# A change to a kernel

A Trainium2 kernel in raw Bass. Each change is traced through the code before it is run; then its result is given, and at the end why.

## The inputs

From the reference program:

~~~python
kernel_name = 'mk_perceiver_d1_seqx_r4_761e1c'
~~~

The reference program's inputs, by name, type and shape:

~~~text
x: float32 [2, 256, 256]
ctx_1024: float32 [2, 4096, 256]
L0_xattn_w_q: float32 [256, 256]
L0_xattn_w_kv: float32 [256, 32]
L0_xattn_w_concat: float32 [256, 256]
L0_attn_W_qkv: float32 [256, 3072]
L0_attn_b_qkv: float32 [3072]
L0_attn_W_out: float32 [1024, 256]
L0_attn_b_out: float32 [256]
L0_ffn_gate_w: float32 [16, 256]
L0_ffn_gate_bias: float32 [16]
L0_ffn_Wg: float32 [16, 128, 256]
L0_ffn_Wu: float32 [16, 128, 256]
L0_ffn_Wd: float32 [16, 256, 128]
L0_ffn_Ws_g: float32 [256, 256]
L0_ffn_Ws_u: float32 [256, 256]
L0_ffn_Ws_d: float32 [256, 256]
~~~

## The kernel

This version passes the check below. Parts that the changes do not touch are left out, as marked.

~~~python
from contextlib import ExitStack
import numpy as np
import concourse.bass as bass
from concourse import mybir
ALU = mybir.AluOpType
ACT = mybir.ActivationFunctionType
AX = mybir.AxisListType.X
F32 = mybir.dt.float32
BF16 = mybir.dt.bfloat16
I32 = mybir.dt.int32
F32R = mybir.dt.float32r
P = 128
B, L, D = 2, 256, 256
S = 4096
T = B * L // P
KD = D // P
XH, XD = 16, 16
KT = S // P
CW = 512
NCH = XH * L // CW
NBLK = CW // P
QUADS = KT // 4
VW = 32
# ... lines 24 to 29 left out
E, I = 16, 128
# ... lines 31 to 33 left out
RU, RD, RG, RH = 6, 4, 3, 3
SPLIT_UP = {3: 0, 5: 1, 7: 2, 9: 3, 11: 4, 12: 5}
SPLIT_DOWN = {5: 0, 7: 1, 9: 2}
AHEAD_D = len(SPLIT_DOWN)
EPS = 1e-5
RSQRT_MAGIC = float(0x5F3759DF)
# ... lines 40 to 47 stand in the diff
def parts_to(c, part):
    return sum(len(max_parts(i)) for i in range(c)) + part + 1
PRO = [("xT", 0), ("kv", 0, 0), ("qT", 0, 0), ("ks", 0, 0), ("ks", 0, 1), ("qs", 0), ("max", 0, 0, 0), ("max", 0, 1, 0),
       ("ks", 0, 2), ("ks", 0, 3), ("max", 0, 2, 0), ("max", 0, 3, 0), ("max", 0, 0, 1), ("kv", 0, 1), ("max", 0, 1, 1),
       ("max", 0, 2, 1), ("ks", 0, 4), ("ks", 0, 5), ("max", 0, 3, 1), ("max", 0, 0, 2), ("ks", 0, 6), ("ks", 0, 7),
       ("max", 0, 1, 2), ("max", 0, 2, 2), ("v", 0, 0), ("max", 0, 3, 2), ("qT", 1, 0), ("max", 0, 0, 3),
# ... lines 54 to 56 left out
LATER = {(0, 11): ("kv", 1, 0), (1, 11): ("v", 1, 0), (2, 11): ("kv", 1, 1), (3, 11): ("v", 1, 1)}
NCHUNK = B * NCH
K_ROWS = (0, 48, 64, 112), (16, 80)
Q_ROWS = (0, 16, 64, 80), (48, 112)
def placed():
    at = {where: [what] for where, what in LATER.items()}
# ... lines 63 to 73 left out
def turns():
    exp_turn, max_turn = {}, {}
    for what in PRO:
        ring = max_turn if what[0] == "max" else exp_turn
# ... lines 78 to 85 stand in the diff
            if s % 2 == 0 and pair_at(g, s):
                max_turn[("max", *pair_at(g, s))] = len(max_turn)
# ... lines 88 to 94 stand in the diff
CYCLE_OF = {pb: n for n, pb in enumerate(CYCLES)}
LAST_OF = [max(n for n, (p, b) in enumerate(CYCLES) if b == batch) for batch in range(B)]
def fills():
    at = {1: [("q", 1), ("v", 0, 2), ("k", 1), ("v", 0, 3)]}
    for n in range(2, NCYC - 6):
        at[n] = [("k" if n % 2 else "q", n // 2 + 1)]
# ... lines 101 to 112 left out
class Chain:
    def __init__(self, eng, sem):
        self.eng, self.sem, self.n, self.extra = eng, sem, 0, 0
# ... lines 116 to 121 left out
    def step(self, ins):
        self.n += 1
        ins.then_inc(self.sem, 1)
        self.eng.wait_ge(self.sem, self.extra + self.n)
def build(nc, x, ctxT, w_q, w_kv, w_cat, w_qk, w_v, b_qkv, w_out, b_out, gate_wT, gate_b, w_up, w_down, out):
    with ExitStack() as stack:
        def sb(name, shape, dt=F32):
            return stack.enter_context(nc.sbuf_tensor(name, shape, dt))
        def sem(name):
            return stack.enter_context(nc.semaphore(name))
        bank = [stack.enter_context(nc.psum_tensor(f"bank{i}", [P, 512], F32)) for i in range(4)]
        pairS = [stack.enter_context(nc.psum_tensor(f"pairS{i}", [P, 1024], F32)) for i in range(2)]
# ... lines 134 to 144 stand in the diff
        xn = sb("xn", [P, T, D])
        xnT = sb("xnT", [P, KD, B * L])
        st6 = sb("st6", [P, T, 6])
        mv = sb("mv", [P, T, 2])
        rv = sb("rv", [P, T])
        ry = sb("ry", [P, T])
# ... lines 151 to 157 stand in the diff
        sden = sb("sden", [P, 4, 2])
        srd = sb("srd", [P, 4, 2])
        bqkv = sb("bqkv", [P, 3, NPAIR])
        bq8 = sb("bq8", [P, NPAIR])
        bo2 = sb("bo2", [1, 2, D])
# ... lines 163 to 166 left out
        PT = Pb[:].rearrange("p a (c k) -> p (a c) k", k=512)
# ... lines 168 to 171 left out
        with ExitStack() as cross:
            def xb(name, shape, dt=F32):
                return cross.enter_context(nc.sbuf_tensor(name, shape, dt))
            identr = xb("identr", [P, P], F32R)
            ctx = [xb(f"ctx{i}", [P, KD, S // 2]) for i in range(2)]
            wq = xb("wq", [P, KD, D])
            wkv = xb("wkv", [P, KD, 2 * XD])
            kvh, kvl = xb("kvh", [P, 2, 512], F32R), xb("kvl", [P, 2, 512], F32R)
            qh, ql = xb("qh", [P, KD, B * L], F32R), xb("ql", [P, KD, B * L], F32R)
            pickK = [xb(f"pickK{i}", [P, 4, P], F32R) for i in range(2)]
# ... lines 182 to 187 stand in the diff
            mxp = xb("mxp", [P, 2 * NBLK, NPAIR_K])
# ... lines 189 to 195 stand in the diff
        wVh, wVl = ([sb(f"{name}{i}", [P, KD * VG], F32R) for i in range(2)] for name in ("wVh", "wVl"))
        xh, xl = sb("xh", [P, KD, B * L], F32R), sb("xl", [P, KD, B * L], F32R)
        wAh, wAl = ([sb(f"{name}{i}", [P, AQ], F32R) for i in range(2)] for name in ("wAh", "wAl"))
        qb = [sb(f"qb{i}", [P, B * L]) for i in range(3)]
        vn = [sb(f"vn{i}", [P, T, VG]) for i in range(2)]
# ... lines 201 to 209 left out
        x_in, wq_in, wkv_in = sem("x_in"), sem("wq_in"), sem("wkv_in")
        late_in = sem("late_in")
        ctx_in = [[sem(f"ctx_in{b}{s}") for s in range(2)] for b in range(B)]
        x1_in = sem("x1_in")
        exp_filled, exp_free = sem("exp_filled"), sem("exp_free")
        max_filled, max_free = sem("max_filled"), sem("max_free")
        low_done, pick_done = sem("low_done"), sem("pick_done")
        plain_done, plain_in = sem("plain_done"), sem("plain_in")
        ks_in, qs_in, rows_in = ([sem(f"{n}_in{i}") for i in range(2)] for n in ("ks", "qs", "rows"))
        mneg_ready, dve_const = sem("mneg_ready"), sem("dve_const")
        wA_in, wV_in = ([sem(f"{n}_in{i}") for i in range(2)] for n in ("wA", "wV"))
        wO_in = [sem(f"wO_in{i}") for i in range(3)]
        wU_in = [sem(f"wU_in{i}") for i in range(RU)]
        wD_in = [sem(f"wD_in{i}") for i in range(RD)]
        out_done = sem("out_done")
        v_init, bq_done = sem("v_init"), sem("bq_done")
        ident_done, const_done = sem("ident_done"), sem("const_done")
        dve_chain, pool_chain = sem("dve_chain"), sem("pool_chain")
# ... lines 228 to 233 stand in the diff
        q_moved, k_moved, v_moved = sem("q_moved"), sem("k_moved"), sem("v_moved")
        s_ps, s_max, s_exp, s_rcp, s_norm = sem("s_ps"), sem("s_max"), sem("s_exp"), sem("s_rcp"), sem("s_norm")
        pT_ps, pT_done, av_ps, aT_done, ao_ps = sem("pT_ps"), sem("pT_done"), sem("av_ps"), sem("aT_done"), sem("ao_ps")
        wO_used = sem("wO_used")
        gate_ps, cw_done, gate_exp = sem("gate_ps"), sem("cw_done"), sem("gate_exp")
        xh_done, xl_done = sem("xh_done"), sem("xl_done")
        wA_hi, wA_lo, wV_hi, wV_lo = sem("wA_hi"), sem("wA_lo"), sem("wV_hi"), sem("wV_lo")
        wU_hi, wU_lo, wD_hi, wD_lo, hT_hi, hT_lo = (sem(n) for n in ("wU_hi", "wU_lo", "wD_hi", "wD_lo",
                                                                     "hT_hi", "hT_lo"))
        up_ps, sil_done, hT_done, down_ps, down_read = (sem("up_ps"), sem("sil_done"), sem("hT_done"),
                                                        sem("down_ps"), sem("down_read"))
# ... lines 245 to 248 left out
        def _(sp):
            sp.dma_start(xs[:, 0:2, :], x_dram[:, 0:2, :]).then_inc(x_in, 16)
            sp.dma_start(wkv[:], w_kv.rearrange("(k p) n -> p k n", p=P)).then_inc(wkv_in, 16)
            sp.dma_start(wq[:], w_q.rearrange("(k p) n -> p k n", p=P)).then_inc(wq_in, 16)
            def load_ctx(b, s):
                sp.dma_start(ctx[s][:], ctxT[b].rearrange("(k p) s -> p k s", p=P)[
                    :, :, s * S // 2:(s + 1) * S // 2]).then_inc(ctx_in[b][s], 16)
            load_ctx(0, 0)
            sp.dma_start(xs[:, 2:4, :], x_dram[:, 2:4, :]).then_inc(x1_in, 16)
            load_ctx(0, 1)
# ... lines 259 to 289 stand in the diff
                    for blk in blocks:
                        at = c * CW + blk * P
                        for n in range(2):
                            sp.dma_start(qparts[32 + n:33 + n, at:at + P].bitcast(F32),
                                         mcols[c % 2][:, n, blk:blk + 1].bitcast(F32)).then_inc(rows_in[c % 2], 16)
            def q_parts(m, b):
                sp.wait_ge(exp_free, EXP_TURN["qT", m, b] + 1)
                sp.wait_ge(low_done, HALVED.index(("qT", m, b)) + 1)
            sp.wait_ge(exp_filled, EXP_TURN["kv", 0, 0] + 1)
            load_ctx(1, 0)
            sp.wait_ge(plain_done, 1)
            place_plain()
            q_parts(0, 0)
# ... lines 303 to 308 stand in the diff
            sp.dma_start(gwT[:], gate_wT.rearrange("(k p) n -> p k n", p=P)).then_inc(late_in, 16)
            def load(buf, src, n, landed):
                row = src[n] if isinstance(n, int) else src[bass.ds(n, 1)].rearrange("o p n -> (o p) n")
                sp.dma_start(buf[:], row).then_inc(landed, 16)
# ... lines 313 to 315 left out
                load(wO[i], w_out, i, wO_in[i])
            sp.dma_start(bqkv[:], b_qkv).then_inc(late_in, 16)
            for j in range(2):
# ... lines 319 to 336 stand in the diff
            def load_up(e):
                if e >= RU:
                    sp.wait_ge(wU_lo, e - RU + 1)
                load(wU[e % RU], w_up, e, wU_in[e % RU])
            def load_down(e):
                if e >= RD:
                    sp.wait_ge(wD_lo, e - RD + 1)
                load(wD[e % RD], w_down, e, wD_in[e % RD])
            for p in range(2, NPAIR):
                sp.wait_ge(wA_lo, p - 1)
# ... lines 347 to 361 left out
            for b in range(B):
                sp.wait_ge(down_read, 2 * (NE - 2) + 1 + b)
                tiles = slice(2 * b, 2 * b + 2)
                sp.dma_start(out_dram[:, tiles, :], xs[:, tiles, :]).then_inc(out_done, 16)
            sp.wait_ge(out_done, 32)
        @block.gpsimd
        def _(pool):
            ch = Chain(pool, pool_chain)
            TT, CP = nc.gpsimd.tensor_tensor, nc.gpsimd.tensor_copy
# ... lines 371 to 377 left out
            for m, n, at in ((pickK[0], 4, K_ROWS[0]), (pickK[1], 4, K_ROWS[1]),
                             (pickQ[0], 8, Q_ROWS[0]), (pickQ[1], 8, Q_ROWS[1])):
                src = ident[:].rearrange("p (j c) -> p j c", j=n)[:, :, 0:XD]
# ... lines 381 to 394 stand in the diff
                    pool.wait_ge(mneg_ready, parts_to(c, part))
                    if c in BY_DMA:
                        hi, lo = (mcols[c % 2][:, n, of] for n in range(2))
# ... lines 398 to 400 left out
                    else:
                        hi, lo = mparts[c % 2][:, :, 32:98:64], mparts[c % 2][:, :, 33:98:64]
                        least = mneg[:, c % 2, :].unsqueeze(2).broadcast_to([P, NBLK, 2])
                        if c >= 2 and c - 2 not in BY_DMA:
# ... lines 405 to 410 stand in the diff
            def low_values(g):
                pool.wait_ge(wV_hi, g + 1)
                TT(wVl[g][:], wV[g][:], wVh[g][:].bitcast(F32), ALU.subtract).then_inc(wV_lo, 1)
            def normalize(u):
                pool.wait_ge(s_rcp, u + 1)
                w = sp_[:, u % 4, :].rearrange("p (h k) -> p h k", h=2)
                TT(w, w, srd[:, u % 4, :].unsqueeze(2).broadcast_to([P, 2, L]), ALU.mult).then_inc(s_norm, 1)
            def low_up(e):
                pool.wait_ge(wU_hi, e + 1)
                TT(wUl[e % RU][:], wU[e % RU][:], wUh[e % RU][:].bitcast(F32), ALU.subtract).then_inc(wU_lo, 1)
            def low_down(e):
                pool.wait_ge(wD_hi, e + 1)
                TT(wDl[e % RD][:], wD[e % RD][:], wDh[e % RD][:].bitcast(F32), ALU.subtract).then_inc(wD_lo, 1)
# ... lines 424 to 453 left out
        def _(pe):
            mm, tr = nc.tensor.matmul, nc.tensor.transpose
            def batch_T(src, b, dst):
                for k in range(KD):
                    for t in range(2):
                        last = tr(dst[:, k * L + t * P:k * L + (t + 1) * P],
                                  src[:, 2 * b + t, k * P:(k + 1) * P], ident[:])
                return last
            def norm_batch_T(n, b, dst):
                pe.wait_ge(ln_done, n)
                batch_T(xn, b, dst).then_inc(xnT_ps, 1)
            known, placed_already = [0, 0], set()
            def placed(what):
                if what[0] == "ks":
                    landed, n = ks_in[what[2] // 4], 24
# ... lines 469 to 475 stand in the diff
                    placed_already.add((landed, n))
                    pe.wait_ge(landed, 16 * n)
            def have(what):
                if what not in EXP_TURN:
                    return placed(what)
                if EXP_TURN[what] + 1 > known[0]:
                    known[0] = EXP_TURN[what] + 1
                    pe.wait_ge(exp_free, known[0])
                if what in HALVED and HALVED.index(what) + 1 > known[1]:
                    known[1] = HALVED.index(what) + 1
                    pe.wait_ge(low_done, known[1])
            def exp_bank(what):
                n = EXP_TURN[what]
                if n >= 3:
                    have(AT_TURN[n - 3])
                return EXP[n % 3]
            def last_bank(s):
# ... lines 493 to 499 stand in the diff
            def max_bank(what):
                n = MAX_TURN[what]
                if n >= 2:
                    pe.wait_ge(max_free, n - 1)
                return pairS[n % 2]
            def x_T(b):
                dst = exp_bank(("xT", b))
                pe.wait_ge(ln_done, b + 1)
                batch_T(xn, b, dst).then_inc(exp_filled, 1)
            def q_T(m, b):
# ... lines 510 to 514 left out
                for k in range(KD):
                    last = mm(dst[:, 0:L], wq[:, k, m * P:(m + 1) * P], xnT[:, k, b * L:(b + 1) * L],
                              start=(k == 0), stop=(k == KD - 1))
                last.then_inc(exp_filled, 1)
            def kv_proj(b, s):
# ... lines 520 to 523 left out
                for k in range(KD):
                    for j in range(4):
                        last = mm(dst[32 * j:32 * j + 32, :], wkv[:, k, :],
                                  ctx[s][:, k, j * 512:(j + 1) * 512],
                                  start=(k == 0), stop=(k == KD - 1))
                last.then_inc(exp_filled, 1)
            def k_rows(b, t):
# ... lines 531 to 535 left out
                mm(dst[:], pickK[1][:, j, :], kvl[:, n % 2, :], start=False, stop=True).then_inc(exp_filled, 1)
            def v_rows_of(b, s):
                dst, n = exp_bank(("v", b, s)), 2 * b + s
                have(("kv", b, s))
                for t in range(4):
                    cols = slice(t * P, (t + 1) * P)
                    mm(dst[:, cols], kvh[:, n % 2, cols], identr[:], start=True, stop=False)
                    last = mm(dst[:, cols], kvl[:, n % 2, cols], identr[:], start=False, stop=True)
                last.then_inc(exp_filled, 1)
# ... lines 545 to 555 stand in the diff
                dst = exp_bank(("rows", c))
                pe.wait_ge(mparts_ready, parts_to(c, 0))
                for i in range(NBLK):
                    last = mm(dst[0:98, i * P:(i + 1) * P], mparts[c % 2][:, i, :], identr[:], start=True, stop=True)
                last.then_inc(exp_filled, 1)
# ... lines 561 to 567 left out
            def max_half(c, blk, kp, i, dst, rows):
                at, k = c * CW + blk * P, (2 * kp + i) * 512
                last = mm(dst[:, i * 512:(i + 1) * 512], qparts[rows, at:at + P],
                          kparts[c // NCH][rows, k:k + 512], start=True, stop=True)
                if i:
                    last.then_inc(max_filled, 1)
# ... lines 574 to 576 left out
            def weighted(g, v, side):
                have(("s", g, 4 * v + 3))
                have(("v", g // NCH, v // 4))
                if v == 0 and g:
                    pe.wait_ge(acc_saved, g)
                cols = slice(side * L, (side + 1) * L)
                for j in range(4):
                    t = 4 * v + j
                    last = mm(ACC[32 * j:32 * j + 32, cols], V[g // NCH][:, t, :], PT[:, t % 8, cols],
                              start=(v == 0 and side == 0), stop=(v == QUADS - 1 and side == 1))
                if side:
                    last.then_inc(pv_done, 1)
# ... lines 589 to 610 stand in the diff
            for what in PRO:
                if what[0] == "max":
                    dst = max_ready(*what[1:])
                    for i in range(2):
                        max_half(*what[1:], i, dst, (FOR_EXP, FOR_MAX)[i])
                else:
                    turn_of[what[0]](*what[1:])
            pe.wait_ge(const_done, 1)
# ... lines 619 to 631 stand in the diff
                        if s == PARTS_AT - 1:
                            norm_batch_T(3, 0, OFF)
                    for what in BETWEEN.get((g, s), ()):
# ... lines 635 to 656 left out
            PJ, SB, AOB, OUTB = [half[0], half[1]], [half[2], half[3]], XB[1], [ACC, MISC]
            def project(dst, terms):
                for k in range(KD):
                    for n, (left, right) in enumerate(terms(k)):
                        last = mm(dst, left, right, start=(k == 0 and n == 0), stop=(k == KD - 1 and n == 2))
# ... lines 662 to 669 left out
            def values(what, dst):
                g, t = what[1:]
                tok = slice(t * P, (t + 1) * P)
# ... lines 673 to 692 left out
            def attn_scores(n):
# ... lines 694 to 699 left out
                for hf in range(2):
                    q0 = b * L + hf * P
                    for h in range(2):
                        r = slice(64 * h, 64 * h + 64)
                        last = mm(SB[h][:, hf * L:(hf + 1) * L], qb[p % 3][r, q0:q0 + P],
                                  kTb[p % 3][r, b * L:(b + 1) * L], start=True, stop=True)
                        if hf:
                            last.then_inc(s_ps, 1)
            def attn_T(u):
# ... lines 709 to 713 left out
                for kt in range(2):
                    for hf in range(2):
                        last = tr(pT_bank(u)[:, kt * L + hf * P:kt * L + (hf + 1) * P],
                                  sp_[:, u % 4, hf * L + kt * P:hf * L + (kt + 1) * P], ident[:])
                last.then_inc(pT_ps, 1)
            def attn_out(n):
# ... lines 720 to 724 left out
                for kt in range(2):
                    for h in range(2):
                        r = slice(64 * h, 64 * h + 64)
                        c = (p % 4) * P + 64 * h
                        last = mm(AOB[r, b * L:(b + 1) * L], vn[p // 4][:, 2 * b + kt, c:c + 64],
                                  spT[:, h, kt * L:(kt + 1) * L], start=(kt == 0), stop=(kt == 1))
                last.then_inc(av_ps, 1)
            def out_product(n):
# ... lines 733 to 735 left out
                for t in (2 * b, 2 * b + 1):
                    last = mm(OUTB[b][:, (t % 2) * D:(t % 2 + 1) * D], aT[p % 3][:, t * P:(t + 1) * P],
                              wO[p % 3][:], start=False, stop=False, skip_group_check=True)
                last.then_inc(wO_used, 1)
# ... lines 740 to 747 left out
            have(("s", G - 1, 29))
            rows_of(0, 1, PJ[1][:, first], first, k_ps)
            for side in range(2):
                weighted(G - 1, QUADS - 1, side)
# ... lines 752 to 758 stand in the diff
            values(("v", 1, 0), bank[0][:])
            values(("v", 1, 1), bank[1][:])
            pe.wait_ge(v_moved, 3)
# ... lines 762 to 791 left out
            GU, DB = [(half[0], half[1]), (half[2], half[3]), (bank[0], bank[1])], [ACC, MISC]
            def gate(b):
                for t in (2 * b, 2 * b + 1):
                    for k in range(KD):
                        for n, xt in enumerate((xh, xl)):
                            last = mm(ACC[:, t * E:(t + 1) * E], xt[:, k, t * P:(t + 1) * P].bitcast(F32), gwT[:, k, :],
                                      start=(k == 0 and n == 0), stop=(k == KD - 1 and n == 1))
                return last
            def up(e, cols=slice(0, B * L)):
# ... lines 801 to 803 left out
                for w, dst in enumerate(GU[e % RG]):
                    for k in range(KD):
                        c = slice((k * 2 + w) * P, (k * 2 + w + 1) * P)
                        for n, (wt, xt) in enumerate(((wUh, xh), (wUh, xl), (wUl, xh))):
                            last = mm(dst[:, cols], wt[e % RU][:, c], xt[:, k, cols],
                                      start=(k == 0 and n == 0), stop=(k == KD - 1 and n == 2))
                if cols.stop == B * L:
                    last.then_inc(up_ps, 1)
            def down(e):
# ... lines 813 to 816 left out
                for b in range(B):
# ... lines 818 to 821 left out
                    for t in (2 * b, 2 * b + 1):
                        for n, (ht, wt) in enumerate(((hh, wDh), (hh, wDl), (hl, wDh))):
                            last = mm(DB[b][:, (t % 2) * D:(t % 2 + 1) * D], ht[e % RH][:, t * P:(t + 1) * P],
                                      wt[e % RD][:], start=(n == 0 and e != 1 and t % 2 == 0),
                                      stop=(n == 2 and e != 0 and t % 2 == 1), skip_group_check=True)
                    last.then_inc(down_ps, 1)
# ... lines 828 to 842 left out
        @block.scalar
        def _(act):
            A = nc.scalar.activation
# ... lines 846 to 853 stand in the diff
                if what[0] == "s" and what[1] == NCHUNK - 1:
                    return LAST[what[2] % LAST_RING][:]
                return EXP[n % 3][:]
            def x_move(b):
                batch_move(b, filled(("xT", b))).then_inc(exp_free, 1)
            def q_high(m, b):
                src = filled(("qT", m, b))
                A(qh[:, m, b * L:(b + 1) * L], src[:, 0:L], ACT.Copy).then_inc(exp_free, 1)
            def kv_high(b, s):
                src = filled(("kv", b, s))
                A(kvh[:, (2 * b + s) % 2, :], src, ACT.Copy).then_inc(exp_free, 1)
            def k_move_rows(b, t):
                src = filled(("ks", b, t))
                if b + t == 0:
                    act.wait_ge(dve_const, 1)
                A(kparts[b][:, t * 512:(t + 1) * 512], src, ACT.Identity, bias=ones_at[:, 0:1]).then_inc(exp_free, 1)
# ... lines 870 to 876 stand in the diff
            def q_move_rows(c):
                src = filled(("qs", c))
                A(qparts[:, c * CW:(c + 1) * CW], src, ACT.Copy).then_inc(exp_free, 1)
            def max_move(c):
                src = filled(("rows", c))
                if c == NCHUNK - 1:
                    A(qparts[96:98, c * CW:(c + 1) * CW], src[96:98, :], ACT.Copy)
                A(qparts[32:34, c * CW:(c + 1) * CW], src[32:34, :], ACT.Copy).then_inc(exp_free, 1)
            move_of = {"xT": x_move, "qT": q_high, "kv": kv_high, "ks": k_move_rows, "v": v_move_rows,
# ... lines 886 to 894 stand in the diff
            for g in range(NCHUNK):
                for s in range(KT):
                    for what in BETWEEN.get((g, s), ()):
# ... lines 898 to 903 left out
                    A(PT[:, s % 8, :], src, ACT.Exp, scale=1.0 / np.sqrt(XD)).then_inc(exp_free, 1)
            PJ, SB = [half[0], half[1]], [half[2], half[3]]
# ... lines 906 to 911 left out
            def v_move(what, src):
                act.wait_ge(v_ps, V_ORDER.index(what) + 1)
                A(vn[what[1]][:, what[2], :], src, ACT.Copy).then_inc(v_moved, 1)
# ... lines 915 to 920 left out
            def exps(u):
# ... lines 922 to 924 left out
                for hf in range(2):
                    last = A(sp_[:, u % 4, hf * L:(hf + 1) * L], SB[u % 2][:, hf * L:(hf + 1) * L], ACT.Exp,
                             bias=smx[:, u % 4, hf:hf + 1], accum_out=sden[:, u % 4, hf:hf + 1])
                last.then_inc(s_exp, 1)
            def out_move(n):
# ... lines 930 to 933 left out
                cols = slice(b * L, (b + 1) * L)
                A(aT[p % 3][:, cols], XB[1][:, cols], ACT.Identity, bias=bqkv[:, 2, p:p + 1]).then_inc(aT_done, 1)
# ... lines 936 to 1010 left out
        def _(dve):
            ch = Chain(dve, dve_chain)
            TT, TS, CP = nc.vector.tensor_tensor, nc.vector.tensor_scalar, nc.vector.tensor_copy
# ... lines 1014 to 1035 left out
            def layer_norm(tiles):
# ... lines 1037 to 1039 left out
                norm_end(tiles)
            def add_batch(b, src):
                flat = xs[:].rearrange("p t d -> p (t d)")[:, b * 512:(b + 1) * 512]
                ch.step(TT(flat, src, flat, ALU.add))
            def close(b):
# ... lines 1045 to 1053 stand in the diff
            def x_low(n, src):
                b = (n - 1) % 2
                cols = slice(b * L, (b + 1) * L)
                dve.wait_ge(xh_done, n)
                TT(xl[:, :, cols], src.rearrange("p (k n) -> p k n", k=KD), xh[:, :, cols].bitcast(F32), ALU.subtract
                   ).then_inc(xl_done, 1)
            def x_parts(src):
                dve.wait_ge(xnT_ps, 1)
                CP(xh[:, :, 0:L], src.rearrange("p (k n) -> p k n", k=KD)).then_inc(xh_done, 1)
                x_low(1, src)
            def low_part(what):
                n = EXP_TURN[what]
                if what[0] == "qT":
                    m, cols = what[1], slice(what[2] * L, (what[2] + 1) * L)
# ... lines 1068 to 1072 left out
                TT(dst, src, high.bitcast(F32), ALU.subtract).then_inc(low_done, 1)
            def row_max(c, blk, kp):
                n = MAX_TURN["max", c, blk, kp]
                dve.wait_ge(max_filled, n + 1)
                nc.vector.reduce_max(mxp[:, c % 2 * NBLK + blk, kp:kp + 1], pairS[n % 2][:], AX).then_inc(max_free, 1)
# ... lines 1078 to 1081 left out
            def block_max(c, n, blocks):
                dve.wait_ge(max_free, n + 1)
                if c >= 2:
                    dve.wait_ge(mparts_ready, parts_to(c - 2, len(max_parts(c - 2)) - 1))
                at = c % 2 * NBLK
                nc.vector.tensor_reduce(out=mneg[:, c % 2, blocks.start:blocks.stop],
# ... lines 1088 to 1107 stand in the diff
                                    ).then_inc(dve_const, 1)
            dve.wait_ge(x1_in, 16)
            layer_norm(range(2, 4))
            for what in PRO:
                if what[0] == "max":
                    row_max(*what[1:])
                elif what in HALVED:
                    low_part(what)
# ... lines 1116 to 1122 stand in the diff
                        close(0)
                        for i in range(2):
                            high(wVh[i], wV[i], wV_in[i], wV_hi)
# ... lines 1126 to 1135 stand in the diff
                    if s % 2 == 0 and pair_at(g, s):
                        row_max(*pair_at(g, s))
            PJ, SB = [half[0], half[1]], [half[2], half[3]]
            def k_move(p, cols, n, src):
# ... lines 1140 to 1142 left out
                TS(kTb[p % 3][:, cols], src[:, cols], bqkv[:, 1, p:p + 1], None, ALU.add).then_inc(k_moved, 1)
# ... lines 1144 to 1147 left out
            def reciprocals(u):
                dve.wait_ge(s_exp, u + 1)
                nc.vector.reciprocal(srd[:, u % 4, :], sden[:, u % 4, :]).then_inc(s_rcp, 1)
            def pT_move(u):
                dve.wait_ge(pT_ps, u + 1)
                if u >= 2:
                    dve.wait_ge(av_ps, u // 2)
                CP(spT[:, u % 2, :], pT_bank(u)).then_inc(pT_done, 1)
# ... lines 1156 to 1161 stand in the diff
            row_max(1)
            reciprocals(0)
            close(1)
# ... lines 1165 to 1205 left out
            U, DB = [half[1], half[3], bank[1][:]], [ACC, MISC]
# ... lines 1207 to 1289 left out
def kernel(x, ctx_1024, L0_xattn_w_q, L0_xattn_w_kv, L0_xattn_w_concat, L0_attn_W_qkv, L0_attn_b_qkv, L0_attn_W_out,
# ... lines 1291 to 1296 left out
    wqk = wqkv[:, :, 0:2, :].reshape(KD, P, 2, NPAIR, P).transpose(3, 1, 0, 2, 4).reshape(NPAIR, P, AQ)
    wv = wqkv[:, :, 2, :].reshape(KD, P, 2, VG).transpose(2, 1, 0, 3).reshape(2, P, KD * VG)
    wout = a(L0_attn_W_out).reshape(NPAIR, P, D)
    bqkv = a(L0_attn_b_qkv).reshape(3, NPAIR, P).transpose(2, 0, 1)
    def up(w):
# ... lines 1302 to 1314 stand in the diff
    }
    arrays = {k: np.ascontiguousarray(v) for k, v in arrays.items()}
    nc = bacc.Bacc("TRN2", target_bir_lowering=False, num_devices=1)
# ... lines 1318 to 1323 left out
~~~

## The check

Each version is built for the chip and then run in the instruction-level simulator with its race detector on. The run must end, and the outputs must be finite and agree with the reference within bounds. A version can fail by a data race, a semaphore race, a deadlock, NaN or inf, wrong values, a read of memory that it has not written, or a refusal by the build. The simulator fills memory that was never written with NaN and refuses most reads of bytes that still belong to an earlier tile. The race detector takes semaphore waits and drains, with what follows from them, as order. Queue order serves between TensorE's matmuls and transposes, except in the row-tile case below; on another engine it does not order a compute instruction's write after an earlier compute instruction's read, whatever the distance. It also counts as data races, when nothing orders them, two engines on one PSUM bank and 32-partition quadrant, reads included; two matmuls from different row tiles of one tiling mode into one bank and quadrant; and two Pool instructions in which different Q7 cores both read or both write the same 16 partitions, the cores being counted from each operand's start partition. A wait on an engine's compute instruction covers its earlier compute instructions. Most reads of SBUF or PSUM bytes last written under another tensor's name are refused, padding included.

## Change 1, to the kernel above

~~~diff
--- before.py
+++ after.py
@@ -40,8 +40,17 @@
 BIG = 3.0e38
 FOR_EXP, FOR_MAX = slice(0, 64), slice(64, 128)
 LEAD = NBLK + 1
-SUMS_AT = 8
 NPAIR_K = S // 1024
+def q_place(c, i):
+    c %= NCH
+    return (i, XD * c) if c >= 4 else (c // 2, XD * (2 * (c % 2) + i))
+def o_place(c, i):
+    c %= NCH
+    return (i, XD * c) if c < 6 else (c - 6, XD * (6 + i))
+def sums_copies(g):
+    return sum(2 if c < 6 else 4 for c in range(g % NCH + 1))
+def q_copies(c):
+    return sum(6 if i % NCH >= 4 else 12 for i in range(c, 0, -2))
 BY_DMA = range(4, 15)
 def max_parts(c):
     return (range(0, NBLK - 1), range(NBLK - 1, NBLK)) if c in BY_DMA else (range(0, NBLK),)
@@ -78,8 +87,6 @@
         ring[what] = len(ring)
     for g in range(NCHUNK):
         for s in range(KT):
-            if s == SUMS_AT and g:
-                max_turn["sums", g - 1] = len(max_turn)
             for what in BETWEEN.get((g, s), ()):
                 exp_turn[what] = len(exp_turn)
             exp_turn["s", g, s] = len(exp_turn)
@@ -88,7 +95,7 @@
     return exp_turn, max_turn
 EXP_TURN, MAX_TURN = turns()
 LAST_RING = 5
-CLOSE_AT, MEAN_AT, PARTS_AT = 2, 13, 25
+CLOSE_AT, MEAN_AT, PARTS_AT = 0, 9, 21
 BY_BATCH = 3
 CYCLES = ([(p, b) for p in range(NPAIR - BY_BATCH) for b in range(B)]
           + [(p, b) for b in range(B) for p in range(NPAIR - BY_BATCH, NPAIR)])
@@ -134,11 +141,10 @@
         ACC = bank[2]
         MISC = bank[3]
         EXP = [bank[0], bank[1], MISC]
-        max_pair_of_sums = MAX_TURN["sums", NCHUNK - 2] % 2
         LAST = [EXP[(EXP_TURN["s", NCHUNK - 1, 0] + i) % 3] for i in range(3)] + [
-            pairS[max_pair_of_sums][:, i * 512:(i + 1) * 512] for i in range(2)]
+            pairS[0][:, i * 512:(i + 1) * 512] for i in range(2)]
         XB = [bank[0], bank[1]]
-        OFF = pairS[(MAX_TURN["sums", NCHUNK - 2] + 1) % 2]
+        OFF = pairS[1]
         half = [pairS[0][:, 0:512], pairS[0][:, 512:1024], pairS[1][:, 0:512], pairS[1][:, 512:1024]]
         ident = sb("ident", [P, P])
         xs = sb("xs", [P, T, D])
@@ -151,7 +157,7 @@
         rt = sb("rt", [P, T])
         wcat = sb("wcat", [P, KD, D])
         Pb = sb("Pb", [P, 4, 1024])
-        O = sb("O", [P, T, D])
+        numer, denom = sb("numer", [P, KD, B * L]), sb("denom", [P, KD, B * L])
         wA = [sb(f"wA{i}", [P, AQ]) for i in range(2)]
         wO = [sb(f"wO{i}", [P, D]) for i in range(3)]
         smx = sb("smx", [P, 4, 2])
@@ -182,6 +188,8 @@
             pickQ = [xb(f"pickQ{i}", [P, 8, P], F32R) for i in range(2)]
             ones_at = xb("ones_at", [P, 1])
             osum = xb("osum", [P, NBLK, XD + 1])
+            O = xb("O", [P, 2, P])
+            quarters = xb("quarters", [2 * XD, 3, 512])
             kparts = [xb(f"kparts{b}", [P, S], F32R) for b in range(B)]
             qparts = xb("qparts", [P, B * XH * L], F32R)
             V = [xb(f"V{b}", [P, KT, VW]) for b in range(B)]
@@ -189,7 +197,7 @@
             mcols = [xb(f"mcols{i}", [P, 2, NBLK], F32R) for i in range(2)]
             mneg = xb("mneg", [P, 2, NBLK])
             mparts = [xb(f"mparts{i}", [P, NBLK, 98], F32R) for i in range(2)]
-            accS = xb("accS", [P, 512])
+            accS = [xb(f"accS{i}", [P, 512]) for i in range(2)]
             oden = xb("oden", [P, NBLK])
         kTb = [sb(f"kTb{i}", [P, B * L]) for i in range(3)]
         wV = [sb(f"wV{i}", [P, KD * VG]) for i in range(2)]
@@ -228,6 +236,8 @@
         ln_done, xnT_ps = sem("ln_done"), sem("xnT_ps")
         mparts_ready = sem("mparts_ready")
         pv_done = sem("pv_done")
+        quarters_in, quarters_added = sem("quarters_in"), sem("quarters_added")
+        sums_in = [sem(f"sums_in{b}") for b in range(B)]
         acc_saved, accT_ps = sem("acc_saved"), sem("accT_ps")
         o_done, oT_ps, oT_done, y_ps = sem("o_done"), sem("oT_ps"), sem("oT_done"), sem("y_ps")
         q_ps, k_ps, v_ps = sem("q_ps"), sem("k_ps"), sem("v_ps")
@@ -259,31 +269,56 @@
             def place_plain():
                 for dst, rows, at in ((kparts[1], slice(32, 48), 0), (qparts, slice(0, 16), CW)):
                     n = dst.shape[1] - at
-                    src = accS[rows, :].bitcast(F32).unsqueeze(1).broadcast_to([16, n // 512, 512])
+                    src = accS[0][rows, :].bitcast(F32).unsqueeze(1).broadcast_to([16, n // 512, 512])
                     for r in (32, 96):
                         sp.dma_start(dst[r:r + 16, at:].bitcast(F32).rearrange("p (a n) -> p a n", n=512), src
                                      ).then_inc(plain_in, 16)
             def place_q(c):
                 if c >= 3:
-                    sp.wait_ge(qs_in[c % 2], 192 * ((c - 1) // 2))
-                for i in range(2):
-                    h = 2 * (c % NCH) + i
-                    r, at, b = h % 8 * XD, c * CW + i * L, c // NCH
-                    for part, rows in zip((qh, ql), Q_ROWS):
-                        for to in rows:
-                            sp.dma_start(qparts[to:to + XD, at:at + L].bitcast(F32),
-                                         part[r:r + XD, h // 8, b * L:(b + 1) * L].bitcast(F32)
+                    sp.wait_ge(qs_in[c % 2], 16 * q_copies(c - 2))
+                at, b = c * CW, c // NCH
+                for part, rows in zip((qh, ql), Q_ROWS):
+                    for to in rows:
+                        dst = qparts[to:to + XD, at:at + CW].bitcast(F32).rearrange("p (i n) -> p i n", i=2)
+                        if c % NCH >= 4:
+                            r = q_place(c, 0)[1]
+                            sp.dma_start(dst, part[r:r + XD, :, b * L:(b + 1) * L].bitcast(F32)
                                          ).then_inc(qs_in[c % 2], 16)
-            def place_k(s):
+                        else:
+                            for i in range(2):
+                                m, r = q_place(c, i)
+                                sp.dma_start(dst[:, i, :], part[r:r + XD, m, b * L:(b + 1) * L].bitcast(F32)
+                                             ).then_inc(qs_in[c % 2], 16)
+            def place_k(s, tiles):
                 sp.wait_ge(exp_free, EXP_TURN["kv", 1, s] + 1)
                 sp.wait_ge(low_done, HALVED.index(("kv", 1, s)) + 1)
-                for j in range(4):
+                for j in tiles:
                     at = (4 * s + j) * 512
                     for part, rows in zip((kvh, kvl), K_ROWS):
                         for to in rows:
                             sp.dma_start(kparts[1][to:to + XD, at:at + 512].bitcast(F32),
                                          part[32 * j:32 * j + XD, s, :].bitcast(F32)
                                          ).then_inc(ks_in[s], 16)
+            def gather(g):
+                sp.wait_ge(acc_saved, g + 1)
+                if g:
+                    b, c = (g - 1) // NCH, (g - 1) % NCH
+                    sp.wait_ge(sums_in[b], 16 * sums_copies(g - 1))
+                for j in range(1, 4):
+                    sp.dma_start(quarters[:, j - 1, :], accS[g % 2][32 * j:32 * j + 32, :]).then_inc(quarters_in, 16)
+            def place_sums(g):
+                b = g // NCH
+                cols = slice(b * L, (b + 1) * L)
+                sp.wait_ge(quarters_added, g + 1)
+                for dst, rows in ((numer, slice(0, XD)), (denom, slice(XD, 2 * XD))):
+                    src = quarters[rows, 0, :].rearrange("p (i n) -> p i n", i=2)
+                    if g % NCH < 6:
+                        r = o_place(g, 0)[1]
+                        sp.dma_start(dst[r:r + XD, :, cols], src).then_inc(sums_in[b], 16)
+                    else:
+                        for i in range(2):
+                            k, r = o_place(g, i)
+                            sp.dma_start(dst[r:r + XD, k, cols], src[:, i, :]).then_inc(sums_in[b], 16)
             def place_rows(c):
                 for part, blocks in enumerate(max_parts(c)):
                     sp.wait_ge(mparts_ready, parts_to(c, part))
@@ -303,6 +338,7 @@
             place_q(1)
             sp.wait_ge(exp_filled, EXP_TURN["kv", 0, 1] + 1)
             load_ctx(1, 1)
+            q_parts(1, 0)
             place_q(2)
             place_q(3)
             sp.dma_start(wcat[:], w_cat.rearrange("(k p) n -> p k n", p=P)).then_inc(late_in, 16)
@@ -319,18 +355,30 @@
                 sp.dma_start(bo2[:, j, :], b_out.rearrange("(o n) -> o n", o=1)).then_inc(late_in, 16)
             sp.dma_start(gb[:], gate_b.rearrange("(o n) -> o n", o=1).broadcast_to([P, E])
                          ).then_inc(late_in, 16)
-            q_parts(1, 0)
-            for c in range(4, 8):
-                place_q(c)
-            for s in range(2):
-                place_k(s)
-            q_parts(1, 1)
+            place_k(0, range(4))
+            gather(0)
+            place_q(4)
+            place_sums(0)
+            gather(1)
+            place_q(5)
+            place_k(1, range(0, 2))
+            place_sums(1)
+            place_k(1, range(2, 4))
             for c in BY_DMA:
+                gather(c - 2)
                 place_rows(c)
-                if c + 4 < NCHUNK:
-                    place_q(c + 4)
+                if c + 2 == NCH:
+                    q_parts(0, 1)
+                if c + 2 == NCH + 2:
+                    q_parts(1, 1)
+                if c + 2 < NCHUNK:
+                    place_q(c + 2)
+                place_sums(c - 2)
             for g in range(2):
                 load(wV[g], w_v, g, wV_in[g])
+            for g in range(NCHUNK - 3, NCHUNK - 1):
+                gather(g)
+                place_sums(g)
             def load_out(p):
                 sp.wait_ge(wO_used, max(CYCLE_OF[p - 3, b] for b in range(B)) + 1)
                 load(wO[p % 3], w_out, p, wO_in[p % 3])
@@ -381,14 +429,22 @@
                 for c in at:
                     CP(m[:, :, c:c + XD], src)
             CP(identr[:], ident[:]).then_inc(pick_done, 1)
-            ch.step(nc.gpsimd.memset(accS[0:64, :], 0.0))
-            nc.gpsimd.memset(accS[32:34, :], 1.0).then_inc(plain_done, 1)
+            ch.step(nc.gpsimd.memset(accS[0][0:64, :], 0.0))
+            nc.gpsimd.memset(accS[0][32:34, :], 1.0).then_inc(plain_done, 1)
             pool.wait_ge(plain_done, 1)
             for m in mparts:
                 ins = nc.gpsimd.memset(m[:].bitcast(F32), 0.0)
             ch.step(ins)
             ch.step(nc.gpsimd.memset(one_row[:], 1.0))
+            ch.step(nc.gpsimd.memset(numer[96:128, 1, L:2 * L], 0.0))
+            ch.step(nc.gpsimd.memset(denom[96:128, 1, L:2 * L], 1.0))
+            ch.step(nc.gpsimd.memset(O[:], 0.0))
             nc.gpsimd.memset(cw[:, :, 0:2], 1.0).then_inc(const_done, 1)
+            def add_quarters(g):
+                pool.wait_ge(quarters_in, 48 * (g + 1))
+                ch.step(TT(quarters[:, 1, :], quarters[:, 1, :], quarters[:, 2, :], ALU.add))
+                ch.step(TT(quarters[:, 0, :], quarters[:, 0, :], accS[g % 2][0:2 * XD, :], ALU.add))
+                TT(quarters[:, 0, :], quarters[:, 0, :], quarters[:, 1, :], ALU.add).then_inc(quarters_added, 1)
             for c in range(NCHUNK):
                 for part, blocks in enumerate(max_parts(c)):
                     of = slice(blocks.start, blocks.stop)
@@ -405,6 +461,9 @@
                             pool.wait_ge(exp_filled, EXP_TURN["rows", c - 2] + 1)
                     ch.step(CP(hi, least))
                     TT(lo, least, hi.bitcast(F32), ALU.subtract).then_inc(mparts_ready, 1)
+                if c >= 2:
+                    add_quarters(c - 2)
+            add_quarters(NCHUNK - 2)
             def low_proj(p):
                 pool.wait_ge(wA_hi, p + 1)
                 TT(wAl[p % 2][:], wA[p % 2][:], wAh[p % 2][:].bitcast(F32), ALU.subtract).then_inc(wA_lo, 1)
@@ -469,7 +528,7 @@
                 elif what[0] == "rows":
                     landed, n = rows_in[what[1] % 2], 8 * ((what[1] - BY_DMA[0]) // 2 + 1)
                 else:
-                    landed, n = qs_in[what[1] % 2], 12 * ((what[1] + 1) // 2)
+                    landed, n = qs_in[what[1] % 2], q_copies(what[1])
                 if not placed_already:
                     pe.wait_ge(plain_in, 64)
                 if (landed, n) not in placed_already:
@@ -493,7 +552,7 @@
                 if s < 3:
                     return exp_bank(("s", NCHUNK - 1, s))
                 if s < LAST_RING:
-                    pe.wait_ge(max_free, MAX_TURN["sums", NCHUNK - 2])
+                    pe.wait_ge(max_free, len(MAX_TURN))
                 else:
                     have(("s", NCHUNK - 1, s - LAST_RING))
                 return LAST[s % LAST_RING]
@@ -545,11 +604,11 @@
             def q_rows(c):
                 dst, b = exp_bank(("qs", c)), c // NCH
                 for i in range(2):
-                    h = 2 * (c % NCH) + i
-                    have(("qT", h // 8, b))
+                    m, r = q_place(c, i)
+                    have(("qT", m, b))
                     src = slice(b * L, (b + 1) * L)
-                    mm(dst[:, i * L:(i + 1) * L], pickQ[0][:, h % 8, :], qh[:, h // 8, src], start=True, stop=False)
-                    last = mm(dst[:, i * L:(i + 1) * L], pickQ[1][:, h % 8, :], ql[:, h // 8, src],
+                    mm(dst[:, i * L:(i + 1) * L], pickQ[0][:, r // XD, :], qh[:, m, src], start=True, stop=False)
+                    last = mm(dst[:, i * L:(i + 1) * L], pickQ[1][:, r // XD, :], ql[:, m, src],
                               start=False, stop=True)
                 last.then_inc(exp_filled, 1)
             def max_rows(c):
@@ -589,22 +648,21 @@
             def sums(g, dst):
                 pe.wait_ge(acc_saved, g + 1)
                 for i in range(NBLK):
-                    last = tr(dst[:, i * P:(i + 1) * P], accS[:, i * P:(i + 1) * P], ident[:])
+                    last = tr(dst[:, i * P:(i + 1) * P], accS[g % 2][:, i * P:(i + 1) * P], ident[:])
                 return last
-            def close_T(b):
-                if b == 0:
-                    pe.wait_ge(max_free, MAX_TURN["sums", NCHUNK - 2])
-                else:
-                    pe.wait_ge(o_done, 1)
-                batch_T(O, b, OFF[:, 0:512] if b == 0 else bank[1]).then_inc(oT_ps, 1)
+            def close_T(dst):
+                pe.wait_ge(o_done, 1)
+                for t in range(2):
+                    last = tr(dst[:, t * P:(t + 1) * P], O[:, t, :], ident[:])
+                last.then_inc(oT_ps, 1)
             def close_product(b):
                 if b == 0:
                     pe.wait_ge(late_in, 16 * 6)
-                pe.wait_ge(oT_done, b + 1)
+                pe.wait_ge(oT_done, 1 + 2 * b)
                 for t in range(2):
                     for k in range(KD):
                         tok = b * L + t * P
-                        last = mm((OFF[:, 512:1024] if b == 0 else MISC)[:, t * D:(t + 1) * D], xnT[:, k, tok:tok + P],
+                        last = mm((OFF[:, 512:1024] if b == 0 else MISC)[:, t * D:(t + 1) * D], numer[:, k, tok:tok + P],
                                   wcat[:, k, :], start=(k == 0), stop=(k == KD - 1))
                 last.then_inc(y_ps, 1)
             pe.wait_ge(ident_done, 1)
@@ -619,13 +677,7 @@
             pe.wait_ge(dve_const, 1)
             for g in range(NCHUNK):
                 for s in range(KT):
-                    if s == SUMS_AT and 0 < g < NCHUNK - 1:
-                        sums(g - 1, max_bank(("sums", g - 1))).then_inc(max_filled, 1)
                     if g == NCHUNK - 1:
-                        if s == CLOSE_AT:
-                            close_T(0)
-                        if s == SUMS_AT:
-                            sums(g - 1, OFF[:, 512:1024]).then_inc(max_filled, 1)
                         if s == MEAN_AT - 1:
                             pe.wait_ge(max_free, len(MAX_TURN))
                             close_product(0)
@@ -752,7 +804,7 @@
             values(("v", 0, 1), SB[1])
             sums(G - 1, bank[0]).then_inc(accT_ps, 1)
             begin_out(ACC)
-            close_T(1)
+            close_T(bank[1])
             pe.wait_ge(v_moved, 2)
             attn_scores(0)
             close_product(1)
@@ -846,8 +898,8 @@
             def batch_move(b, src):
                 return A(xnT[:, :, b * L:(b + 1) * L], src.rearrange("p (k n) -> p k n", k=KD), ACT.Copy)
             def close_move(b):
-                act.wait_ge(oT_ps, b + 1)
-                batch_move(b, bank[1][:]).then_inc(oT_done, 1)
+                act.wait_ge(oT_ps, 1)
+                A(numer[96:128, 1, b * L:(b + 1) * L], bank[1][96:128, 0:L], ACT.Copy).then_inc(oT_done, 1)
             def filled(what):
                 n = EXP_TURN[what]
                 act.wait_ge(exp_filled, n + 1)
@@ -870,7 +922,7 @@
             def v_move_rows(b, s):
                 src = filled(("v", b, s))
                 if b + s == 0:
-                    act.wait_ge(v_init, 2 * B)
+                    act.wait_ge(v_init, B)
                 nat = src.rearrange("p (t j c) -> p j t c", t=4, j=4)
                 A(V[b][:, s * 16:(s + 1) * 16, 0:XD].rearrange("p (j t) c -> p j t c", t=4),
                   nat[:, :, :, XD:2 * XD], ACT.Copy).then_inc(exp_free, 1)
@@ -886,9 +938,9 @@
                        "qs": q_move_rows, "rows": max_move}
             def sums_move(g):
                 act.wait_ge(pv_done, g * QUADS + QUADS)
-                if g:
-                    act.wait_ge(max_filled, MAX_TURN["sums", g - 1] + 1)
-                A(accS[:], ACC[:], ACT.Copy).then_inc(acc_saved, 1)
+                if g >= 2:
+                    act.wait_ge(quarters_added, g - 1)
+                A(accS[g % 2][:], ACC[:], ACT.Copy).then_inc(acc_saved, 1)
             for what in PRO:
                 if what[0] != "max":
                     move_of[what[0]](*what[1:])
@@ -1045,9 +1097,11 @@
                 dve.wait_ge(y_ps, b + 1)
                 add_batch(b, OFF[:, 512:1024] if b == 0 else MISC[:])
                 layer_norm(range(2 * b, 2 * b + 2))
-            def oT_move():
-                dve.wait_ge(oT_ps, 1)
-                CP(xnT[:, :, 0:L], OFF[:, 0:512].rearrange("p (k n) -> p k n", k=KD)).then_inc(oT_done, 1)
+            def divide(b):
+                cols = slice(b * L, (b + 1) * L)
+                dve.wait_ge(sums_in[b], 16 * sums_copies(NCHUNK - 2 if b else NCH - 1))
+                ch.step(nc.vector.reciprocal(denom[:, :, cols], denom[:, :, cols]))
+                TT(numer[:, :, cols], numer[:, :, cols], denom[:, :, cols], ALU.mult).then_inc(oT_done, 1)
             def high(dst, full, here, done):
                 dve.wait_ge(here, 16)
                 CP(dst[:], full[:]).then_inc(done, 1)
@@ -1088,20 +1142,17 @@
                                         in_=mxp[:, at + blocks.start:at + blocks.stop, :],
                                         op=ALU.max, axis=AX, negate=True).then_inc(mneg_ready, 1)
             def sums_rows(g, src, done):
-                b, c = g // NCH, g % NCH
                 quarters = src[:, 0:512].rearrange("p (i k c) -> p i c k", i=NBLK, k=4)
                 ch.step(nc.vector.reduce_sum(osum[:], quarters[:, :, 0:XD + 1, :], AX))
                 ch.step(nc.vector.reciprocal(oden[:], osum[:, :, XD]))
                 den = oden[:].rearrange("p (h t o) -> p h t o", t=2, o=1)
-                dst = O[:, 2 * b:2 * b + 2, c * 2 * XD:(c + 1) * 2 * XD].rearrange("p t (h d) -> p h t d", h=2)
+                dst = O[:, :, 96:128].rearrange("p t (h d) -> p h t d", h=2)
                 TT(dst, osum[:, :, 0:XD].rearrange("p (h t) d -> p h t d", t=2), den.broadcast_to([P, 2, 2, XD]),
                    ALU.mult).then_inc(done, 1)
             dve.wait_ge(x_in, 16)
             layer_norm(range(0, 2))
             for b in range(B):
-                nc.vector.memset(V[b][:], 0.0).then_inc(v_init, 1)
-                dve.wait_ge(v_init, 2 * b + 1)
-                nc.vector.memset(V[b][:, :, XD:XD + 1], 1.0).then_inc(v_init, 1)
+                nc.vector.memset(V[b][:, :, XD:VW], 1.0).then_inc(v_init, 1)
             dve.wait_ge(ident_done, 1)
             both = ident[:].rearrange("p (a c) -> p a c", a=2)[:, :, 32:34]
             nc.vector.tensor_reduce(out=ones_at[:], in_=both, op=ALU.add, axis=mybir.AxisListType.XY
@@ -1116,7 +1167,7 @@
             for g in range(NCHUNK):
                 for s in range(KT):
                     if s == CLOSE_AT and g == NCHUNK - 1:
-                        oT_move()
+                        divide(0)
                         for i in range(2):
                             high(wAh[i], wA[i], wA_in[i], wA_hi)
                     if s == MEAN_AT and g == NCHUNK - 1:
@@ -1126,10 +1177,6 @@
                     if s == PARTS_AT and g == NCHUNK - 1:
                         x_parts(OFF[:, 0:512])
                         TS(bq8[:], bqkv[:, 0, :], 1.0 / np.sqrt(AD), None, ALU.mult).then_inc(bq_done, 1)
-                    if s == SUMS_AT and g:
-                        n = MAX_TURN["sums", g - 1]
-                        dve.wait_ge(max_filled, n + 1)
-                        sums_rows(g - 1, OFF[:, 512:1024] if g == NCHUNK - 1 else pairS[n % 2], max_free)
                     for what in BETWEEN.get((g, s), ()):
                         if what in HALVED:
                             low_part(what)
@@ -1156,6 +1203,7 @@
             first, second = slice(0, L), slice(L, 2 * L)
             dve.wait_ge(late_in, 16 * 6)
             k_move(0, first, 1, PJ[1])
+            divide(1)
             dve.wait_ge(accT_ps, 1)
             sums_rows(NCHUNK - 1, bank[0], o_done)
             row_max(0)
@@ -1302,13 +1350,21 @@
         return a(w).reshape(-1, I, KD, P).transpose(0, 3, 2, 1)
     def gate_up(g, u):
         return np.stack([up(g), up(u)], axis=3).reshape(-1, P, KD * 2 * I)
+    def in_rows(place):
+        at = np.empty((KD, P), int)
+        for c in range(NCH):
+            for i in range(2):
+                k, r = place(c, i)
+                at[k, r:r + XD] = (2 * c + i) * XD + np.arange(XD)
+        return at.reshape(-1)
     shared_d = a(L0_ffn_Ws_d).T.reshape(2, P, D)
     w_up = np.concatenate([gate_up(L0_ffn_Ws_g, L0_ffn_Ws_u), gate_up(L0_ffn_Wg, L0_ffn_Wu)], axis=0)
     w_down = np.concatenate([shared_d, a(L0_ffn_Wd).transpose(0, 2, 1)], axis=0)
     arrays = {
         "x": a(x),
         "ctxT": a(ctx_1024).transpose(0, 2, 1),
-        "w_q": a(L0_xattn_w_q), "w_kv": a(L0_xattn_w_kv), "w_cat": a(L0_xattn_w_concat),
+        "w_q": a(L0_xattn_w_q)[:, in_rows(q_place)], "w_kv": a(L0_xattn_w_kv),
+        "w_cat": a(L0_xattn_w_concat)[in_rows(o_place)],
         "w_qk": wqk, "w_v": wv, "b_qkv": bqkv, "w_out": wout, "b_out": a(L0_attn_b_out),
         "gate_wT": a(L0_ffn_gate_w).T, "gate_b": a(L0_ffn_gate_bias),
         "w_up": w_up, "w_down": w_down,
~~~

### Trace

1. Hunks in order.
 - Helpers `q_place`, `o_place`, `sums_copies`, `q_copies`; the "sums" turns leave the max ring; `CLOSE_AT, MEAN_AT, PARTS_AT` become 0, 9, 21.
 - `LAST` and `OFF` name `pairS[0]` and `pairS[1]` directly.
 - Outer `O` gives way to `numer`, `denom`; `O [P,2,P]`, `quarters`, a second `accS` join the cross scope.
 - Semaphores `quarters_in`, `quarters_added`, `sums_in[b]`.
 - SP: merged `place_q`, split `place_k`, `gather`, `place_sums`, new order.
 - Pool: three memsets, `add_quarters`.
 - PE: `q_copies`, `q_place`, new `close_T`, `numer` as left operand.
 - ACT: `close_move` writes `numer[96:128, 1]`, `v_init` waits `B`, `sums_move` alternates.
 - DVE: `divide`, V ones, smaller `sums_rows`.
 - Host: columns of `w_q` and rows of `w_cat` permuted.

2. Placement. NCH = 8. `q_place`: chunks 0, 1 take m=0 rows 0 to 63, chunks 2, 3 m=1 rows 0 to 63, chunks 4 to 7 rows 64 to 127 of both m. `o_place`: chunks 0 to 5 rows 0 to 95 of both k, chunk 6 k=0 rows 96 to 127, chunk 7 k=1 rows 96 to 127. Each (k, row) appears once, and `in_rows` writes `(2c+i)*16+d` at `q_place(c, i)` for `w_q` and at `o_place(c, i)` for `w_cat`. `pickQ[..][:, r // XD]` for chunk 0 gives slots 0 and 1. Each permutation agrees with its placement.

3. Counts for q. `Q_ROWS` holds 4+2 rows, so 12 DMAs for a low chunk and 6 for a high one. `q_copies(1)`=12, `q_copies(2)`=12, `q_copies(4)`=18, `q_copies(6)`=24, `q_copies(8)`=36. `place_q(c)` waits `16 * q_copies(c - 2)` before adding to the same semaphore, so no PE wait can be met by a mixture of chunks. The merged copy is [16,2,256] on both sides. Chunks 2, 3 need qT 1 0, and `q_parts(1, 0)` now stands before them. At c=6 `q_parts(0, 1)` precedes `place_q(8)`; at c=8 `q_parts(1, 1)` precedes `place_q(10)`. Chunks 4, 5, then 6 to 15 are all placed.

4. Does SP's longer order deadlock? The printed names suggest maxes run about five blocks ahead; `pair_at` itself is left out. On that reading chunk c's maxes end in chunk c-1. `gather(0)` waits `acc_saved` 1, early in chunk 1; `add_quarters(0)` follows Pool's c=2 parts, late in chunk 1; `place_q(4)` is ahead of `place_sums(0)` and is wanted late in chunk 2. `place_q(5)` comes early in chunk 2 and is wanted late in chunk 3. In the loop at c, `gather(c-2)` stands before `place_rows(c)`, while Pool does c's parts and then `add_quarters(c-2)`; each side's need is issued earlier. Middle trip c=9: `gather(7)` needs `acc_saved` 8 and `sums_in[0]` at 16*16, from `place_sums(6)` at c=8. Last: `gather(14)` needs `acc_saved` 15; `add_quarters(14)` needs 720 on `quarters_in`. No cycle is seen.

5. Can `quarters` be overwritten while read? `gather(g)` waits `sums_in` for all copies of g-1; `place_sums(g-1)` had waited `quarters_added` g. At g=8 the formula gives `sums_in[0]` >= 16*20, from 6*2+2*4. At g=9 it gives `sums_in[1]` >= 32. The three Pool adds are separated by `ch.step`. The check takes waits and drains, not queue order, as order between dependent Pool instructions, and those steps supply the waits. This closes.

6. `accS`. ACT writes slot g%2 after `quarters_added` g-1, meaning `add_quarters(g-2)` finished, which itself followed the three gathers. For g=15 that is `add_quarters(13)`; PE reads slot 1 after `acc_saved` 16. Is slot 0 still feeding `place_plain` at g=0? PE waits `plain_in` 64 before its first placed operand, and `pv_done` follows that on PE. Pool's reads of `accS` follow `quarters_in`, hence `acc_saved`. Ordered.

7. Sums. V columns 16 to 31 are now all ones, so quarters rows 0:16 hold numerators and 16:32 sixteen equal denominators. `v_init` gets two increments and ACT waits 2; columns 0:16 are written by ACT. Every V column is therefore written. Adding slots 1, 2 and `accS[0:32]` totals the four 32-row groups.

8. Division. `divide(0)` waits 320, so all of batch 0 is present. `divide(1)` waits 16*16, chunks 8 to 14, and the missing place `[96:128, 1, L:2L]` was memset to 0 and 1 by Pool before `const_done`, which PE waits and DVE inherits through later PE semaphores. The reciprocal is stepped before the multiply. `oT_done` goes 1 (divide 0), 2 (divide 1), 3 (ACT); ACT waits `oT_ps`, PE issues that after `o_done`, and DVE raises `o_done` after `divide(1)`. `close_product(1)` waits 3. No mixture.

9. Last chunk. `O[:, t, 96+16h+d]` transposed puts (h,d) on partitions 96+16h+d and tokens at t*128. `o_place(15, i)` is (1, 96+16i), matching `numer[96:128, 1]`. O's other columns are zeroed by Pool, so nothing unwritten enters the transpose. ACT reads `bank[1][96:128, 0:L]`, 32 partitions starting at a quadrant.

10. PSUM. The old ring had 256 maxes and 15 sums; the last sums turn was 270, even, so `pairS[0]` and OFF=`pairS[1]` were already the choice. `last_bank` waits `max_free` 256 for slots 3 and 4; `close_product(0)` waits the same at s=8. DVE reads OFF's upper half at s=9, and `norm_batch_T(3, 0, OFF)` waits `ln_done` 3 at s=20, before `x_parts` at 21. Bank order closes.

11. Early wV loads. They stay after the BY_DMA loop, before the last gathers, and land on the start of the reused region, where `ctx` lay and is long dead. wVh at MEAN 9 waits `wV_in`.

12. Reuse of cross bytes by later tensors. With VG=512, `vn[1]` lands roughly at 61 to 70 KB of the region, covering `osum`, `O` and most of `quarters`. Its writes follow PE's `values(("v", 1, 0))`, after `close_T` and `o_done`, so after DVE's wait on `sums_in[1]`. The tail of `quarters` lies in slots 1 and 2, dead after `quarters_added` 15, which SP waits. `accS` end moves too; lines 201 to 209 and 347 to 361 are left out.

13. Space. Outside grows by 8192-4096, the cross scope by 1024+6144+2048 bytes. The cross stage comes to about 203 KB from printed shapes against about 213 KB usable, by the Trainium skill's SBUF page (224 KiB less 16 KiB); a few small tensors are unseen. The later stage grows only by 4096 and cannot be totalled.

14. Forecast. No printed line leaves an access unordered or a count wrong. The riskiest new access is the refill of the single `quarters` buffer, closed by `sp.wait_ge(sums_in[b], 16 * sums_copies(g - 1))`. Remaining doubt is the unseen allocation and unprinted callers. A pass is expected.

Verdict before the run: it passes the check (chance of passing: 77 in 100).

### Result

The version passed the check. It also gave the right result on a Trainium2 chip.

## Why change 1 passed

A near version failed with a data race:

~~~text
RaceCondition: Serialization hazard (Pool instruction with Q7 core 0 writing SBUF partitions 96-111 then Pool instruction with Q7 core 6 writing SBUF partitions 96-111): the earlier instruction is Pool instruction #31 and engine Pool is only synchronized with Pool instructions through #29 when the current instruction issues; two Q7 cores both reading, or both writing, the same 16 SBUF partitions at the same time can corrupt data and hang the Pool engine (seen on trn2 hardware). Make the Pool engine wait for the earlier instruction's completion before it issues the current one.
Earlier instruction:
[cut]
~~~

From that version to this one:

~~~diff
--- before.py
+++ after.py
@@ -142,9 +142,8 @@
         MISC = bank[3]
         EXP = [bank[0], bank[1], MISC]
-        last_pair = (len(MAX_TURN) - 1) % 2
         LAST = [EXP[(EXP_TURN["s", NCHUNK - 1, 0] + i) % 3] for i in range(3)] + [
-            pairS[last_pair][:, i * 512:(i + 1) * 512] for i in range(2)]
+            pairS[0][:, i * 512:(i + 1) * 512] for i in range(2)]
         XB = [bank[0], bank[1]]
-        OFF = pairS[1 - last_pair]
+        OFF = pairS[1]
         half = [pairS[0][:, 0:512], pairS[0][:, 512:1024], pairS[1][:, 0:512], pairS[1][:, 512:1024]]
         ident = sb("ident", [P, P])
@@ -438,7 +437,7 @@
             ch.step(ins)
             ch.step(nc.gpsimd.memset(one_row[:], 1.0))
-            nc.gpsimd.memset(numer[96:128, 1, L:2 * L], 0.0)
-            nc.gpsimd.memset(denom[96:128, 1, L:2 * L], 1.0)
-            nc.gpsimd.memset(O[:], 0.0)
+            ch.step(nc.gpsimd.memset(numer[96:128, 1, L:2 * L], 0.0))
+            ch.step(nc.gpsimd.memset(denom[96:128, 1, L:2 * L], 1.0))
+            ch.step(nc.gpsimd.memset(O[:], 0.0))
             nc.gpsimd.memset(cw[:, :, 0:2], 1.0).then_inc(const_done, 1)
             def add_quarters(g):
~~~

The place most easily broken is Pool's new setup. `numer[96:128, 1, L:2 * L]` and `denom[96:128, 1, L:2 * L]` start at partition 96, while `O[:]` starts at 0. Cores are counted from the operand's start, so core 0 serves partitions 96-111 in the first two memsets and core 6 serves them in the third. Queue order does not hold the cores apart; the check's rule and the message both say so.

In the passing version each of the three memsets sits in `ch.step(...)`, which increments `pool_chain` and waits before the next issue. The wait after the `denom` memset is what `O[:]` needs.

The near version had the three memsets bare. Its message names a core 0 write and then a core 6 write of partitions 96-111, with Pool synchronized only through #29. The earlier #31 is likely the `denom` memset, #29 the stepped `one_row` memset, and the later one likely `O[:]`; the message does not name the tensors. Wrapping these lines removed the race.

The remaining order holds as printed: `quarters` is refilled only after `sums_in`, and `accS[g % 2]` only after `quarters_added` reaches g - 1. The pass agrees with this, and the chip run was right.

The trace in hindsight. The forecast was right. Steps 3 to 8 carried it: the recounts hold (`q_copies` 12, 12, 18, 24, 36; `sums_copies` 20 and 16; `quarters_in` 720). 

The gap is coverage. Step 8 used the memsets for their values and their order before `const_done`, and step 5 tested only the Pool adds, so the core conflict between start 96 and start 0 was never asked about. Step 14 named the `quarters` refill instead.

Step 4 rested on the unprinted `pair_at`, as it said; steps 12 and 13 on unprinted allocations. The pass settles those doubts about deadlock, reuse and space for this build and the simulator; the chip's right result is separate evidence.

To carry over. When a change adds Pool instructions whose operands start at different partitions, count the Q7 cores from each start and look for a completion wait between any two in which different cores write, or read, the same 16 partitions, even when the tensors differ.
